# A change to a kernel

A Trainium2 kernel in raw Bass. Each change is traced through the code before it is run; then its result is given, and at the end why.

## The inputs

From the reference program:

~~~python
kernel_name = 'mk_conv_attn_hybrid_d2_conv_nchw128_r2_78ef41'
_drawn_inputs = setup_inputs
def setup_inputs(seed: int=0):
    np.random.seed(seed)
    _w = jnp.asarray
    def _rec_inputs():
        import jax
        import jax.numpy as jnp
        _gk = jax.random.key(seed)
        x = -0.0005207 + 1.001 * jax.random.normal(jax.random.fold_in(_gk, 1), (4, 64, 32, 32), jnp.float32)
        return x
    x = _rec_inputs()
    def _L0_conv_setup():
        import jax, jax.numpy as jnp
        import numpy as np
        B, C, H, W = (4, 64, 32, 32)
        MEDIA_C = 32
        key = jax.random.key(seed)
        ks = jax.random.split(key, 5)
        return {'x': jax.random.normal(ks[0], (B, C, H, W), dtype=jnp.float32), 'wq': jax.random.normal(ks[1], (MEDIA_C, C), dtype=jnp.float32) * (1.0 / np.sqrt(C)), 'wk': jax.random.normal(ks[2], (MEDIA_C, C), dtype=jnp.float32) * (1.0 / np.sqrt(C)), 'wv': jax.random.normal(ks[3], (MEDIA_C, C), dtype=jnp.float32) * (1.0 / np.sqrt(C)), 'wo': jax.random.normal(ks[4], (C, MEDIA_C), dtype=jnp.float32) * (1.0 / np.sqrt(MEDIA_C))}
    _L0_conv_all = _L0_conv_setup()
    _L0_conv_in = {k: v for k, v in _L0_conv_all.items() if k in ('wq', 'wk', 'wv', 'wo')}
    del _L0_conv_all
    def _L1_attn_setup():
        import jax, jax.numpy as jnp
        import numpy as np
        key = jax.random.key(seed)
        inputs = jax.random.normal(key, (4, 2048, 64), dtype=jnp.float32)
        return {'inputs': inputs}
    _L1_attn_all = _L1_attn_setup()
    _L1_attn_in = {k: v for k, v in _L1_attn_all.items() if k in ()}
    del _L1_attn_all
    def _L1_ffn_setup():
        import jax, jax.numpy as jnp
        import numpy as np
        B, N, D, C, E, K = (8, 4096, 64, 64, 8, 2)
        key = jax.random.key(seed)
        k0, k1, k2 = jax.random.split(key, 3)
        x = jax.random.normal(k0, (B, N, D), dtype=jnp.float32)
        router_w = jax.random.normal(k1, (D, E), dtype=jnp.float32) * 0.05
        router_b = jnp.zeros((E,), dtype=jnp.float32)
        expert_w = jax.random.normal(k2, (E, D, C), dtype=jnp.float32) * (1.0 / np.sqrt(D))
        expert_b = jnp.zeros((E, C), dtype=jnp.float32)
        return {'x': x, 'router_w': router_w, 'router_b': router_b, 'expert_w': expert_w, 'expert_b': expert_b}
    _L1_ffn_all = _L1_ffn_setup()
    _L1_ffn_in = {k: v for k, v in _L1_ffn_all.items() if k in ('router_w', 'router_b', 'expert_w', 'expert_b')}
    del _L1_ffn_all
    return {'x': x, 'L0_conv_wq': _L0_conv_in['wq'], 'L0_conv_wk': _L0_conv_in['wk'], 'L0_conv_wv': _L0_conv_in['wv'], 'L0_conv_wo': _L0_conv_in['wo'], 'L1_ffn_router_w': _L1_ffn_in['router_w'], 'L1_ffn_router_b': _L1_ffn_in['router_b'], 'L1_ffn_expert_w': _L1_ffn_in['expert_w'], 'L1_ffn_expert_b': _L1_ffn_in['expert_b']}
def setup_inputs(seed=0):
    import zlib
    import numpy as np
    out = dict(_drawn_inputs(seed))
    spreads = {'L1_ffn_router_b': (0.0, 0.1), 'L1_ffn_expert_b': (0.0, 0.274)}
    factors = {}
    for name, (base, spread) in spreads.items():
        noise = np.random.default_rng([zlib.crc32(name.encode()), seed]).standard_normal(out[name].shape)
        drawn = base * np.exp(spread * noise) if base else spread * noise
        out[name] = jnp.asarray(drawn.astype(out[name].dtype))
    for name, factor in factors.items():
        out[name] = (out[name] * factor).astype(out[name].dtype)
    return out
~~~

## The kernel

This version passes the check below. Parts that the changes do not touch are left out, as marked.

~~~python
from contextlib import ExitStack
import concourse.bass as bass
from concourse import mybir
ALU = mybir.AluOpType
ACT = mybir.ActivationFunctionType
AX = mybir.AxisListType
F32 = mybir.dt.float32
F32R = mybir.dt.float32r
F16 = mybir.dt.float16
P = 128
B, C, N, M, E = 4, 64, 1024, 32, 8
CHUNK = 512
T = N // P
EPS = 1e-5
ONE = M
ROW = 3 * M
ROOT_C = float(C) ** 0.5
SHIFT = float(C) / 2
RING = 3
ON_POOL = [0, 2]
ON_VECTOR = 3
SUM_ORDER = [1, 0, 3, 2]
MX_AT = [[], [0], [1, 2], [3], [4, 5], [6, 7], [], []]
FIRST = (["w3", "q", "k", "vx"] + [f"mx{i}" for i in range(T)] + ["mrow"] + [f"st{j}" for j in range(T)]
         + ["q+", "k+", "po", "vx+"])
BODY = []
LAST = []
for j in range(T):
    BODY += ["mrow"] * (j == 7) + [f"s{j}"] + [f"mx{i}" for i in MX_AT[j]] + ["yT-"] * (j == 5)
    LAST += [f"s{j}"]
for j in range(T):
    BODY += [f"st{j}"] + {5: ["wT"], 7: ["rt"]}.get(j, [])
BODY = [(name, n % RING) for n, name in enumerate(BODY)]
BODY += [("q+", 1), ("k+", 2), ("po", 0), ("e0", 1), ("e1", 0), ("vx+", 2), ("e3", 2), ("e2", 1)]
LAST += ["yT-", "wT", "rt", "e0", "e1", "e2", "e3"]
LAST = [(name, n % RING) for n, name in enumerate(LAST)]
FIRST = [(name, n % RING) for n, name in enumerate(FIRST)]
def chunk(h):
    return slice(h * CHUNK, (h + 1) * CHUNK)
def use(uses, name):
    return [n for n, _ in uses].index(name)
def last_use(uses, buf):
    return ([n for n, b in uses if b == buf] or [None])[-1]
def col(tile):
    return (tile % 2) * CHUNK + (tile // 2) * P
def build(nc, x, wq, wk, wv, wo, rw, rb, ew, eb, out):
    ctx = ExitStack()
    with ctx:
        def sb(name, shape, dt=F32):
            return ctx.enter_context(nc.sbuf_tensor(name, shape, dt))
        def sem(name):
            return ctx.enter_context(nc.semaphore(name))
        ident = sb("ident", [P, P])
# ... lines 54 to 56 left out
        minus_half = sb("minus_half", [P, T])
        shift = sb("shift", [P, 1])
        ramp = sb("ramp", [P, T, E])
# ... lines 60 to 67 left out
        e1 = sb("e1", [P, E * C], F32R)
        e2 = sb("e2", [P, E * C], F32R)
        r_in = sb("r_in", [P, E])
        r12 = sb("r12", [P, 2, E], F32R)
        rb_all = sb("rb_all", [P, E])
# ... lines 73 to 86 left out
        prob2 = sb("prob2", [P, 2, N])
        agg = sb("agg", [P, CHUNK])
        rinv1 = sb("rinv1", [P, T])
        tok1 = sb("tok1", [P, T, C])
# ... lines 91 to 96 left out
        zst = sb("zst", [P, N], F16)
        zsw = sb("zsw", [P, N], F16)
        rsum2 = sb("rsum2", [P, T])
        rinv2 = sb("rinv2", [P, T])
        att2 = sb("att2", [P, CHUNK])
        tok2 = sb("tok2", [P, T, C])
        odiv = sb("odiv", [P, T, C])
        stats2 = sb("stats2", [P, T, 6])
        sm2 = sb("sm2", [P, 7, T])
        cen2 = sb("cen2", [P, T, C])
        wdup = sb("wdup", [P, T, 2, C])
        wst = sb("wst", [P, N], F32R)
        lg_1 = sb("lg_1", [P, T, E])
        lg = sb("lg", [P, T, E])
        top8 = sb("top8", [P, T, E])
        cand = sb("cand", [P, 2, T, E])
        cand2 = sb("cand2", [P, T, E])
        landing = sb("landing", [P, 1])
        pick1 = sb("pick1", [P, T, E])
        pick2 = sb("pick2", [P, T, E])
        gm = sb("gm", [P, 7, T])
        gate = sb("gate", [P, 2 * T, E])
# ... lines 119 to 127 left out
        ring = ctx.enter_context(nc.psum_tensor("ring", [P, RING, 2, CHUNK], F32))
        acc1 = ctx.enter_context(nc.psum_tensor("acc1", [P, CHUNK], F32))
        acc2 = ctx.enter_context(nc.psum_tensor("acc2", [P, CHUNK], F32))
        s_fill = sem("ring_filled")
# ... lines 132 to 173 left out
        s_p2 = sem("probs2_ready")
        s_av2 = sem("att2_summed")
        s_att2 = sem("att2_ready")
        s_o = sem("att2_turned")
        s_oT = sem("att2_read")
        s_t2 = sem("rinv2_ready")
        s_tk2 = sem("tok2_ready")
        s_ln2 = sem("ln2_step")
        s_ve2 = sem("var2_ready")
        s_cen2 = sem("centered2_ready")
        s_rs2 = sem("rstd2_ready")
        s_wT = sem("w_transposed")
        s_w = sem("w_ready")
        s_wr = sem("w_rounded")
        s_ws = sem("w_split")
        s_lg1 = sem("logits_first_part")
        s_lg = sem("logits_ready")
        s_top = sem("top2_step")
        s_gap = sem("logit_gap_ready")
        s_eg = sem("gap_exp_ready")
        s_gate = sem("gates_ready")
        s_gT = sem("gates_turned")
        s_gt = sem("gates_transposed")
# ... lines 197 to 204 left out
        s_y = sem("y_ready")
        s_ob = sem("out_ready")
        s_out = sem("out_stored")
        s_ob_free = sem("ob_free")
        RELEASE = {"w3": (s_wts, 3, 3), "q": (s_qks, 2, 2), "k": (s_qks, 2, 4), "vx": (s_vx, 2, 2),
                   "q+": (s_qf, 1, 1), "k+": (s_kf, 1, 1), "vx+": (s_vx, 2, 4),
                   "mrow": (s_mrow, 2, 2), "po": (s_po, 1, 1),
                   "wT": (s_ws, 2, 2), "rt": (s_lg, 1, 1), "yT-": (s_ob, 1, 2)}
        RELEASE.update({f"mx{i}": (s_mx, T, i + 1) for i in range(T)})
        RELEASE.update({f"st{j}": (s_p1, T, j + 1) for j in range(T)})
        RELEASE.update({f"s{j}": (s_p2, T, j + 1) for j in range(T)})
        RELEASE.update({f"e{g}": (s_prod, T // 2, T // 2 + g + 1) for g in range(T // 2)})
        NEXT = {"q+", "k+", "vx+", "mrow", "po"} | {f"mx{i}" for i in range(T)} | {f"st{j}" for j in range(T)}
        def release(name, part, i):
            s, per, at = RELEASE[name]
            image = i + (part == "body" and name in NEXT) - (name == "yT-")
            return s, image * per + at
        def place(part, name, i):
            uses = {"first": FIRST, "body": BODY, "last": LAST}[part]
            idx = use(uses, name)
            k = uses[idx][1]
            before = last_use(uses[:idx], k)
            if part == "first":
                return k, idx, (before, "first", 0) if before else None
            if part == "body":
                before = (before, "body", i) if before else (last_use(BODY, k), "body", i - 1)
                return k, len(FIRST) + i * len(BODY) + idx, before
            before = (before, "last", B - 1) if before else (last_use(BODY, k), "body", B - 2)
            return k, len(FIRST) + (B - 1) * len(BODY) + idx, before
# ... lines 234 to 236 left out
            def then(self, instruction):
                self.n += 1
                instruction.then_inc(self.s, 1)
                self.engine.wait_ge(self.s, self.base + self.n)
            def end(self):
                assert self.n == self.per, (self.n, self.per)
# ... lines 243 to 280 left out
        def _(pool):
# ... lines 282 to 300 left out
            pool.wait_ge(s_pool, 3)
            pool.affine_select(out=tile_mask[:, :], in_=tile_mask[:, :], compare_op=ALU.is_ge, fill=0.0, base=E - 1,
                               pattern=[[E, T]], channel_multiplier=-1).then_inc(s_const, 1)
            def rstd(b, s_ve, s_rs, sm):
                pool.wait_ge(s_ve, b + 1)
                pool.tensor_tensor(sm[:, 3, :], sm[:, 2, :], minus_half[:, :], ALU.pow).then_inc(s_rs, 1)
            def split_x(b, slot):
                pool.wait_ge(s_xr, b + 2)
                first = xst[C:P, :]
                pool.tensor_tensor(first, slot, first.bitcast(F32), ALU.subtract).then_inc(s_xs, 1)
                pool.wait_ge(s_xs, b + 2)
            def split_q(b):
# ... lines 313 to 328 left out
            def residual(b, tree):
                tree.then(pool.tensor_tensor(yres[:, :, :], ysum[:, :, :], tok2[:, :, :], ALU.add))
                pool.wait_ge(s_gbs, b + 2)
                pool.tensor_tensor(y[:, :, :], yres[:, :, :], ybias[:, :, :], ALU.add).then_inc(s_y, 1)
# ... lines 333 to 350 left out
                residual(i, tree)
                tree.end()
            b = B - 1
            rstd(b, s_ve2, s_rs2, sm2)
            for n, g in enumerate(ON_POOL):
                pool.wait_ge(s_prod, (T // 2) * (b + 1) + g + 1)
                pool.tensor_tensor(half[:, :, :, :], prod[:, g, 0:E // 2], prod[:, g, E // 2:E], ALU.add).then_inc(s_half, 1)
                pool.wait_ge(s_half, (T // 2) * (b + 1) + n + 1)
                pool.tensor_tensor(quart[:, :, :, :], half[:, 0:E // 4], half[:, E // 4:E // 2], ALU.add).then_inc(s_tree, 1)
                pool.wait_ge(s_tree, b * (2 * (T // 2) + 1) + n + 1)
                pool.tensor_tensor(ysum[:, 2 * g:2 * g + 2, :], quart[:, 0], quart[:, 1], ALU.add).then_inc(s_tail, 1)
                pool.wait_ge(s_tail, n + 1)
        @block.tensor
        def _(pe):
            def take(part, name, i):
                k, _, before = place(part, name, i)
                if before:
                    pe.wait_ge(*release(*before))
                return ring[:, k]
            def flat(buf):
                return buf.rearrange("p a n -> p (a n)")
# ... lines 372 to 415 left out
            def weigh(acc, stationary, prob, j, s_p, s_sum, b):
                pe.wait_ge(s_p, T * b + j + 1)
                for h in range(2):
                    mm = pe.matmul(acc[h * C:(h + 1) * C, :], stationary[:, j, :], prob[:, j % 2, h * CHUNK:(h + 1) * CHUNK],
                                   start=(j == 0), stop=(j == T - 1))
                if j == T - 1:
                    mm.then_inc(s_sum, 1)
# ... lines 423 to 430 left out
            def u_transposed(b):
                pe.wait_ge(s_gbs, b + 1)
                pe.wait_ge(s_uh, b + 1)
                pe.wait_ge(s_u, b + 1)
                for which, bank in ((1, acc2), (0, acc1)):
                    for tile in range(T):
                        c = col(tile)
                        mm = pe.transpose(bank[:, :].bitcast(F16)[:, c:c + P],
                                          uhl[:, tile, which:which + 2, :].rearrange("p a c -> p (a c)"), ident_h[:, :])
                    mm.then_inc(s_uT, 1)
            def scores2(part, i, b, j):
                buf = take(part, f"s{j}", i)
                if j == 0:
                    pe.wait_ge(s_z, 2 * (b + 1))
                z = zst[:, col(j):col(j) + P]
                for h in range(2):
                    pe.matmul(buf[:, h, :], z, zst[:, h * CHUNK:(h + 1) * CHUNK], start=True, stop=False)
                    mm = pe.matmul(buf[:, h, :], z, zsw[:, h * CHUNK:(h + 1) * CHUNK], start=False, stop=True)
                mm.then_inc(s_fill, 1)
            y_flat = y[:, :, :].rearrange("p t c -> p (t c)")
            def back_transposed(part, i, name, src, s_src, value):
                buf = take(part, name, i)
                pe.wait_ge(s_src, value)
                for t in range(4):
                    mm = pe.transpose(buf[:, 0, t * P:(t + 1) * P], src[:, t * P:(t + 1) * P], ident[:, :])
                mm.then_inc(s_fill, 1)
            def att2_transposed(b):
                pe.wait_ge(s_att2, b + 1)
                for t in range(4):
                    mm = pe.transpose(acc2[:, t * P:(t + 1) * P], att2[:, t * P:(t + 1) * P], ident[:, :])
                mm.then_inc(s_o, 1)
            def w_transposed(part, i, b):
                buf = take(part, "wT", i)
                for h in range(2):
                    pe.wait_ge(s_w, 2 * b + h + 1)
                    for tile in range(h, T, 2):
                        c = col(tile)
                        mm = pe.transpose(flat(buf)[:, c:c + P], wdup[:, tile].rearrange("p a c -> p (a c)"), ident[:, :])
                    mm.then_inc(s_fill if h else s_wT, 1)
            def route(part, i, b):
                buf = take(part, "rt", i)
                pe.wait_ge(s_ws, 2 * (b + 1))
                for tile in range(T):
                    toks = wst[:, col(tile):col(tile) + P]
                    mm = pe.matmul(buf[:, 0, tile * 2 * E:(tile + 1) * 2 * E], toks, r12[:, :, :].rearrange("p a e -> p (a e)"),
                                   start=True, stop=True)
                mm.then_inc(s_fill, 1)
            def experts(part, i, b, g):
                buf = take(part, f"e{g}", i)
                for h in range(2):
                    toks = wst[:, col(2 * g + h):col(2 * g + h) + P]
                    pe.matmul(buf[:, h, :], toks, e1[:, :], start=True, stop=False)
                    mm = pe.matmul(buf[:, h, :], toks, e2[:, :], start=False, stop=True)
                mm.then_inc(s_fill, 1)
            def gates_transposed(b):
                pe.wait_ge(s_oT, b + 1)
                pe.wait_ge(s_gate, b + 1)
                pe.transpose(acc2[:, 0:P], gate[:, :, :].rearrange("p t e -> p (t e)"), ident[:, :]).then_inc(s_gT, 1)
# ... lines 489 to 492 left out
            def keep_clock(n):
                for _ in range(n):
                    pe.matmul(acc1[:, :], filler[:, 0:P], filler[:, :], start=True, stop=True)
# ... lines 496 to 564 left out
                u_transposed(i + 1)
                experts("body", i, i, 2)
            b = B - 1
            for j in range(T):
                scores2("last", b, b, j)
                if j:
                    weigh(acc2, u, prob2, j - 1, s_p2, s_av2, b)
            weigh(acc2, u, prob2, T - 1, s_p2, s_av2, b)
            att2_transposed(b)
            back_transposed("last", b, "yT-", y_flat, s_y, b + 1)
            keep_clock(26)
            w_transposed("last", b, b)
            keep_clock(4)
            route("last", b, b)
            experts("last", b, b, 0)
            experts("last", b, b, 1)
            experts("last", b, b, 2)
            keep_clock(8)
            gates_transposed(b)
            keep_clock(5)
            experts("last", b, b, 3)
            pe.wait_ge(s_tk2, B)
            pe.wait_ge(s_gt, B)
            for t in SUM_ORDER:
                part_sum = (acc1, acc2)[t // 2][:, t % 2 * P:(t % 2 + 1) * P]
# ... lines 590 to 606 left out
        def _(act):
            def filled(part, name, i):
                k, n, _ = place(part, name, i)
                act.wait_ge(s_fill, n + 1)
                return ring[:, k]
            def flat(buf):
                return buf.rearrange("p a n -> p (a n)")
            def round_x(slot):
                act.activation(xst[:, :], slot, ACT.Copy).then_inc(s_xr, 1)
# ... lines 616 to 633 left out
            def exp2(part, i, j):
                act.activation(prob2[:, j % 2, :], flat(filled(part, f"s{j}", i)), ACT.Exp, bias=shift[:, :],
                               accum_out=rsum2[:, j:j + 1]).then_inc(s_p2, 1)
            def copy_sums(dst, src, s_sum, b, s_ready):
                act.wait_ge(s_sum, b + 1)
                act.activation(dst, src, ACT.Copy).then_inc(s_ready, 1)
            def copy_high(b):
                act.wait_ge(s_un, b + 1)
                act.activation(uhl[:, :, 2, :], u[:, :, :], ACT.Copy).then_inc(s_uh, 1)
            def stack_swapped(b):
                act.wait_ge(s_uT, 2 * b + 1)
                act.activation(zsw[:, :], acc2[:, :].bitcast(F16), ACT.Copy).then_inc(s_z, 1)
            def round_w(part, i, b):
                k, used, _ = place(part, "wT", i)
                for h in range(2):
                    if h:
                        act.wait_ge(s_fill, used + 1)
                    else:
                        act.wait_ge(s_wT, b + 1)
                    act.activation(wst[:, h * CHUNK:(h + 1) * CHUNK], ring[:, k, h, :], ACT.Copy).then_inc(s_wr, 1)
            def gap_exp(b):
                act.wait_ge(s_gap, b + 1)
                act.activation(gm[:, 3, :], gm[:, 2, :], ACT.Exp).then_inc(s_eg, 1)
            def copy_gates(b):
                act.wait_ge(s_gT, b + 1)
                act.activation(gate_t[:, :], acc2[0:T * E, 0:P], ACT.Copy).then_inc(s_gt, 1)
            def result(part, name, i, image):
                buf = filled(part, name, i)
                act.wait_ge(s_ob_free, image + 1)
                act.activation(ob[:, :], buf[:, 0, :], ACT.Copy).then_inc(s_ob, 1)
# ... lines 664 to 720 left out
                copy_high(i + 1)
                stack_swapped(i + 1)
            b = B - 1
            for j in range(T):
                exp2("last", b, j)
            copy_sums(att2[:, :], acc2[:, :], s_av2, b, s_att2)
            result("last", "yT-", b, b)
            round_w("last", b, b)
            gap_exp(b)
            copy_gates(b)
            act.wait_ge(s_ob_free, B + 1)
            for half_sum in range(2):
                act.wait_ge(s_yT, 2 * (half_sum + 1))
                cols = slice(half_sum * CHUNK // 2, (half_sum + 1) * CHUNK // 2)
                act.activation(ob[:, cols], (acc1, acc2)[half_sum][:, 0:CHUNK // 2], ACT.Copy).then_inc(s_ob, 1)
        @block.vector
        def _(dve):
            def filled(part, name, i):
                k, n, _ = place(part, name, i)
                dve.wait_ge(s_fill, n + 1)
                return ring[:, k]
            def flat(buf):
                return buf.rearrange("p a n -> p (a n)")
            def wide(a, n):
                return a.unsqueeze(2).to_broadcast([P, T, n])
            def row_max(part, i, tile):
                dve.tensor_reduce(rowmax[:, tile:tile + 1], flat(filled(part, f"mx{tile}", i)), AX.X, ALU.max).then_inc(s_mx, 1)
            def negate_max(b):
                dve.wait_ge(s_mx, T * (b + 1))
                hi = nmax[:, :, ROW:ROW + 1]
                rm = rowmax[:, :].unsqueeze(2)
                dve.tensor_scalar(hi, rm, -1.0, None, ALU.mult).then_inc(s_nm, 1)
                dve.wait_ge(s_nm, 2 * b + 1)
                dve.scalar_tensor_tensor(out=nmax[:, :, ROW + 1:ROW + 2], in0=rm, scalar=-1.0, in1=hi.bitcast(F32),
                                         op0=ALU.mult, op1=ALU.subtract).then_inc(s_nm, 1)
# ... lines 756 to 758 left out
            def tokens1(part, i, b):
# ... lines 760 to 764 left out
                dve.tensor_tensor(tdiv[:, :, :].rearrange("p (a t) c -> p a t c", a=2), po[:, :, :, 0:C],
                                  r4.to_broadcast([P, 2, 4, C]), ALU.mult).then_inc(s_po, 1)
                dve.wait_ge(s_po, b + 1)
                dve.wait_ge(s_vx, 2 * b + 2)
                dve.tensor_tensor(tok1[:, :, :], tdiv[:, :, :], xt[:, :, :], ALU.add).then_inc(s_tk1, 1)
            def norm_stats(tok, s_tok, stats, sm, cen, s_ln, s_ve, s_cen, b):
                dve.wait_ge(s_tok, b + 1)
                ln = Steps(dve, s_ln, 3, b)
                for tile in range(T):
                    last = dve.bn_stats(stats[:, tile, :], tok[:, tile, :])
                ln.then(last)
                mean_e, var_e, mean_o, var_o = (stats[:, :, k] for k in (1, 2, 4, 5))
                dve.tensor_tensor(sm[:, 0, :], mean_e, mean_o, ALU.subtract)
                dve.scalar_tensor_tensor(out=sm[:, 4, :], in0=var_e, scalar=C * EPS, in1=var_o, op0=ALU.add, op1=ALU.add)
                ln.then(dve.tensor_tensor(sm[:, 1, :], mean_e, mean_o, ALU.add))
                dve.scalar_tensor_tensor(out=sm[:, 5, :], in0=sm[:, 0, :], scalar=C / 4.0, in1=sm[:, 0, :],
                                         op0=ALU.mult, op1=ALU.mult)
                ln.then(dve.tensor_scalar(sm[:, 6, :], sm[:, 1, :], -ROOT_C / 2, None, ALU.mult))
                ln.end()
                dve.tensor_tensor(sm[:, 2, :], sm[:, 4, :], sm[:, 5, :], ALU.add).then_inc(s_ve, 1)
                dve.scalar_tensor_tensor(out=cen[:, :, :], in0=tok[:, :, :], scalar=ROOT_C, in1=wide(sm[:, 6, :], C),
                                         op0=ALU.mult, op1=ALU.add).then_inc(s_cen, 1)
            def normalize1(b):
                dve.wait_ge(s_cen1, b + 1)
                dve.wait_ge(s_rs1, b + 1)
                dve.tensor_tensor(u[:, :, :], cen1[:, :, :], wide(sm1[:, 3, :], C), ALU.mult).then_inc(s_un, 1)
                dve.wait_ge(s_un, b + 1)
                dve.tensor_copy(uhl[:, :, 0, :], u[:, :, :]).then_inc(s_uh1, 1)
                dve.wait_ge(s_uh1, b + 1)
                dve.tensor_tensor(uhl[:, :, 1, :], u[:, :, :], uhl[:, :, 0, :], ALU.subtract).then_inc(s_u, 1)
# ... lines 795 to 797 left out
            def tokens2(b):
                dve.wait_ge(s_p2, T * (b + 1))
                dve.reciprocal(rinv2[:, :], rsum2[:, :]).then_inc(s_t2, 1)
                dve.wait_ge(s_t2, b + 1)
                dve.wait_ge(s_o, b + 1)
                dve.tensor_tensor(odiv[:, :, :], acc2[:, :].rearrange("p (t c) -> p t c", c=C), wide(rinv2[:, :], C),
                                  ALU.mult).then_inc(s_oT, 1)
                dve.wait_ge(s_oT, b + 1)
                dve.wait_ge(s_y, b + 1)
                dve.tensor_tensor(tok2[:, :, :], odiv[:, :, :], tok1[:, :, :], ALU.add).then_inc(s_tk2, 1)
            def normalize2(b):
                dve.wait_ge(s_cen2, b + 1)
                dve.wait_ge(s_rs2, b + 1)
                for h in range(2):
                    tiles = slice(h, T, 2)
                    shape = [P, T // 2, 2, C]
                    dve.tensor_tensor(wdup[:, tiles, :, :], cen2[:, tiles, :].unsqueeze(2).to_broadcast(shape),
                                      sm2[:, 3, tiles].unsqueeze(2).unsqueeze(3).to_broadcast(shape), ALU.mult).then_inc(s_w, 1)
            def split_w(part, i, b):
                k, _, _ = place(part, "wT", i)
                for h in range(2):
                    dve.wait_ge(s_wr, 2 * b + h + 1)
                    lo = wst[C:P, h * CHUNK:(h + 1) * CHUNK]
                    dve.tensor_tensor(lo, ring[C:P, k, h, :], lo.bitcast(F32), ALU.subtract).then_inc(s_ws, 1)
            def top2(part, i, b):
                buf = filled(part, "rt", i)
                parts = buf[:, 0, 0:2 * T * E].rearrange("p (t a e) -> p t a e", a=2, e=E)
                dve.tensor_tensor(lg_1[:, :, :], parts[:, :, 0, :],
                                  rb_all[:, :].unsqueeze(1).to_broadcast([P, T, E]), ALU.add).then_inc(s_lg1, 1)
                dve.wait_ge(s_lg1, b + 1)
                dve.tensor_tensor(lg[:, :, :], parts[:, :, 1, :], lg_1[:, :, :], ALU.add).then_inc(s_lg, 1)
                dve.wait_ge(s_lg, b + 1)
                top = Steps(dve, s_top, 9, b)
                dve.tensor_copy(landing[:, :], lg[:, 0, 0:1])
                for tile in range(T):
                    last = dve.max(top8[:, tile, :], lg[:, tile, :])
                top.then(last)
                dve.tensor_tensor(gm[:, 2, :], top8[:, :, 1], top8[:, :, 0], ALU.subtract).then_inc(s_gap, 1)
                both = lg[:, :, :].unsqueeze(1).to_broadcast([P, 2, T, E])
                top.then(dve.tensor_tensor(cand[:, :, :, :], both, top8[:, :, 0:2].rearrange("p t n -> p n t").unsqueeze(3)
                                           .to_broadcast([P, 2, T, E]), ALU.is_equal))
                top.then(dve.tensor_tensor(cand[:, :, :, :], cand[:, :, :, :],
                                           ramp[:, :, :].unsqueeze(1).to_broadcast([P, 2, T, E]), ALU.mult))
                top.then(dve.tensor_reduce(gm[:, 0, :], cand[:, 0, :, :], AX.X, ALU.max))
                top.then(dve.tensor_tensor(pick1[:, :, :], cand[:, 0, :, :], wide(gm[:, 0, :], E), ALU.is_equal))
                dve.scalar_tensor_tensor(out=cand2[:, :, :], in0=pick1[:, :, :], scalar=-2.0 * E, in1=cand[:, 1, :, :],
                                         op0=ALU.mult, op1=ALU.add)
                dve.wait_ge(s_eg, b + 1)
                top.then(dve.tensor_scalar(gm[:, 4, :], gm[:, 3, :], 1.0, None, ALU.add))
                dve.tensor_reduce(gm[:, 1, :], cand2[:, :, :], AX.X, ALU.max)
                top.then(dve.reciprocal(gm[:, 5, :], gm[:, 4, :]))
                dve.tensor_tensor(pick2[:, :, :], cand2[:, :, :], wide(gm[:, 1, :], E), ALU.is_equal)
                top.then(dve.tensor_tensor(gm[:, 6, :], gm[:, 3, :], gm[:, 5, :], ALU.mult))
                dve.tensor_tensor(pick2[:, :, :], pick2[:, :, :], wide(gm[:, 6, :], E), ALU.mult)
                top.then(dve.tensor_tensor(pick1[:, :, :], pick1[:, :, :], wide(gm[:, 5, :], E), ALU.mult))
                top.end()
                dve.tensor_tensor(gate[:, 0:T, :], pick1[:, :, :], pick2[:, :, :], ALU.add).then_inc(s_gate, 1)
            def weigh_experts(part, i, b, g):
                buf = filled(part, f"e{g}", i)
                if g == 0:
                    dve.wait_ge(s_gate, b + 1)
                dve.wait_ge(s_half, (T // 2) * b + g + 1)
                gates = gate[:, 2 * g:2 * g + 2, :].unsqueeze(3).to_broadcast([P, 2, E, C])
                dve.tensor_tensor(prod[:, g].rearrange("p e h c -> p h e c"), buf.rearrange("p h (e c) -> p h e c", c=C),
                                  gates, ALU.mult).then_inc(s_prod, 1)
# ... lines 863 to 923 left out
                weigh_experts("body", i, i, 2)
                weigh_experts("body", i, i, 3)
            b = B - 1
            tokens2(b)
            norm_stats(tok2, s_tk2, stats2, sm2, cen2, s_ln2, s_ve2, s_cen2, b)
            normalize2(b)
            split_w("last", b, b)
            top2("last", b, b)
            for g in range(T // 2):
                weigh_experts("last", b, b, g)
            t = ON_VECTOR
            dve.wait_ge(s_prod, (T // 2) * B + t + 1)
            dve.tensor_reduce(ysum[:, 2 * t:2 * t + 2, :], prod[:, t].rearrange("p e h c -> p h c e"), AX.X,
                              ALU.add).then_inc(s_tail_v, 1)
_INS = ["x", "L0_conv_wq", "L0_conv_wk", "L0_conv_wv", "L0_conv_wo", "L1_ffn_router_w", "L1_ffn_router_b",
        "L1_ffn_expert_w", "L1_ffn_expert_b"]
def kernel(**inputs):
# ... lines 941 to 946 left out
    for name in _INS:
        a = _np.ascontiguousarray(inputs[name])
        arrays[f"in_{name}"] = a
        args.append(nc.dram_tensor(f"in_{name}", a.shape, _mybir.dt.from_np(a.dtype), kind="ExternalInput").ap())
    shape = inputs["x"].shape
    args.append(nc.dram_tensor("out_0", shape, _mybir.dt.float32, kind="ExternalOutput").ap())
# ... lines 953 to 955 left out
~~~

## The check

Each version is built for the chip and then run in the instruction-level simulator with its race detector on. The run must end, and the outputs must be finite and agree with the reference within bounds. A version can fail by a data race, a semaphore race, a deadlock, NaN or inf, wrong values, a read of memory that it has not written, or a refusal by the build. The simulator fills memory that was never written with NaN and refuses most reads of bytes that still belong to an earlier tile.

## Change 1, to the kernel above

~~~diff
--- before.py
+++ after.py
@@ -24,19 +24,25 @@
 FIRST = (["w3", "q", "k", "vx"] + [f"mx{i}" for i in range(T)] + ["mrow"] + [f"st{j}" for j in range(T)]
          + ["q+", "k+", "po", "vx+"])
 BODY = []
-LAST = []
+PARTS = [(j, None) for j in range(T // 2)] + [(j, a) for a in range(2) for j in range(T // 2, T)]
+LAST = [f"s{n}" for n in range(len(PARTS))]
 for j in range(T):
     BODY += ["mrow"] * (j == 7) + [f"s{j}"] + [f"mx{i}" for i in MX_AT[j]] + ["yT-"] * (j == 5)
-    LAST += [f"s{j}"]
 for j in range(T):
     BODY += [f"st{j}"] + {5: ["wT"], 7: ["rt"]}.get(j, [])
 BODY = [(name, n % RING) for n, name in enumerate(BODY)]
 BODY += [("q+", 1), ("k+", 2), ("po", 0), ("e0", 1), ("e1", 0), ("vx+", 2), ("e3", 2), ("e2", 1)]
-LAST += ["yT-", "wT", "rt", "e0", "e1", "e2", "e3"]
+LAST += ["yT-", "wT", "rt2", "e0", "e1", "e2", "e3"]
 LAST = [(name, n % RING) for n, name in enumerate(LAST)]
 FIRST = [(name, n % RING) for n, name in enumerate(FIRST)]
 def chunk(h):
     return slice(h * CHUNK, (h + 1) * CHUNK)
+def half_cols(buf, a):
+    return buf.rearrange("p (h n) -> p h n", h=2)[:, :, a * CHUNK // 2:(a + 1) * CHUNK // 2]
+def half_tiles(a):
+    return slice(a * T // 2, (a + 1) * T // 2)
+def by_chunk(bank):
+    return bank.rearrange("p (h n) -> p h n", h=2)
 def use(uses, name):
     return [n for n, _ in uses].index(name)
 def last_use(uses, buf):
@@ -97,6 +103,7 @@
         zst = sb("zst", [P, N], F16)
         zsw = sb("zsw", [P, N], F16)
         rsum2 = sb("rsum2", [P, T])
+        rsum_half = sb("rsum_half", [P, 2, T // 2])
         rinv2 = sb("rinv2", [P, T])
         att2 = sb("att2", [P, CHUNK])
         tok2 = sb("tok2", [P, T, C])
@@ -176,6 +183,8 @@
         s_att2 = sem("att2_ready")
         s_o = sem("att2_turned")
         s_oT = sem("att2_read")
+        s_rsum = sem("last_sums_ready")
+        s_rt = sem("routed")
         s_t2 = sem("rinv2_ready")
         s_tk2 = sem("tok2_ready")
         s_ln2 = sem("ln2_step")
@@ -209,10 +218,10 @@
         RELEASE = {"w3": (s_wts, 3, 3), "q": (s_qks, 2, 2), "k": (s_qks, 2, 4), "vx": (s_vx, 2, 2),
                    "q+": (s_qf, 1, 1), "k+": (s_kf, 1, 1), "vx+": (s_vx, 2, 4),
                    "mrow": (s_mrow, 2, 2), "po": (s_po, 1, 1),
-                   "wT": (s_ws, 2, 2), "rt": (s_lg, 1, 1), "yT-": (s_ob, 1, 2)}
+                   "wT": (s_ws, 2, 2), "rt": (s_lg, 1, 1), "rt2": (s_lg, 1, 2), "yT-": (s_ob, 1, 2)}
         RELEASE.update({f"mx{i}": (s_mx, T, i + 1) for i in range(T)})
         RELEASE.update({f"st{j}": (s_p1, T, j + 1) for j in range(T)})
-        RELEASE.update({f"s{j}": (s_p2, T, j + 1) for j in range(T)})
+        RELEASE.update({f"s{n}": (s_p2, T, n + 1) for n in range(len(PARTS))})
         RELEASE.update({f"e{g}": (s_prod, T // 2, T // 2 + g + 1) for g in range(T // 2)})
         NEXT = {"q+", "k+", "vx+", "mrow", "po"} | {f"mx{i}" for i in range(T)} | {f"st{j}" for j in range(T)}
         def release(name, part, i):
@@ -301,9 +310,9 @@
             pool.wait_ge(s_pool, 3)
             pool.affine_select(out=tile_mask[:, :], in_=tile_mask[:, :], compare_op=ALU.is_ge, fill=0.0, base=E - 1,
                                pattern=[[E, T]], channel_multiplier=-1).then_inc(s_const, 1)
-            def rstd(b, s_ve, s_rs, sm):
+            def rstd(b, s_ve, s_rs, sm, tiles=slice(0, T)):
                 pool.wait_ge(s_ve, b + 1)
-                pool.tensor_tensor(sm[:, 3, :], sm[:, 2, :], minus_half[:, :], ALU.pow).then_inc(s_rs, 1)
+                pool.tensor_tensor(sm[:, 3, tiles], sm[:, 2, tiles], minus_half[:, tiles], ALU.pow).then_inc(s_rs, 1)
             def split_x(b, slot):
                 pool.wait_ge(s_xr, b + 2)
                 first = xst[C:P, :]
@@ -351,7 +360,8 @@
                 residual(i, tree)
                 tree.end()
             b = B - 1
-            rstd(b, s_ve2, s_rs2, sm2)
+            for a in range(2):
+                rstd(b + a, s_ve2, s_rs2, sm2, half_tiles(a))
             for n, g in enumerate(ON_POOL):
                 pool.wait_ge(s_prod, (T // 2) * (b + 1) + g + 1)
                 pool.tensor_tensor(half[:, :, :, :], prod[:, g, 0:E // 2], prod[:, g, E // 2:E], ALU.add).then_inc(s_half, 1)
@@ -565,25 +575,73 @@
                 u_transposed(i + 1)
                 experts("body", i, i, 2)
             b = B - 1
-            for j in range(T):
-                scores2("last", b, b, j)
-                if j:
-                    weigh(acc2, u, prob2, j - 1, s_p2, s_av2, b)
-            weigh(acc2, u, prob2, T - 1, s_p2, s_av2, b)
-            att2_transposed(b)
+            def scores2_part(n):
+                j, a = PARTS[n]
+                if a is None:
+                    scores2("last", b, b, j)
+                    return
+                buf = take("last", f"s{n}", b)
+                z = zst[:, col(j):col(j) + P]
+                for h in range(2):
+                    lo = h * CHUNK + a * CHUNK // 2
+                    to = buf[:, 0, h * CHUNK // 2:(h + 1) * CHUNK // 2]
+                    pe.matmul(to, z, zst[:, lo:lo + CHUNK // 2], start=True, stop=False)
+                    mm = pe.matmul(to, z, zsw[:, lo:lo + CHUNK // 2], start=False, stop=True)
+                mm.then_inc(s_fill, 1)
+            def weigh_part(n):
+                j, part_a = PARTS[n]
+                pe.wait_ge(s_p2, T * b + n + 1)
+                for a in range(2) if part_a is None else (part_a,):
+                    for h in range(2):
+                        lo = h * CHUNK + a * CHUNK // 2
+                        mm = pe.matmul((acc2, acc1)[a][h * C:(h + 1) * C, 0:CHUNK // 2], u[:, j, :],
+                                       prob2[:, n % 2, lo:lo + CHUNK // 2], start=(j == 0), stop=(j == T - 1))
+                if j == T - 1:
+                    mm.then_inc(s_av2, 1)
+            def att2_turned(a):
+                pe.wait_ge(s_att2, b + a + 1)
+                for t in (2 * a, 2 * a + 1):
+                    to = CHUNK // 2 + t % 2 * P
+                    mm = pe.transpose((acc2, acc1)[a][:, to:to + P], att2[:, t * P:(t + 1) * P], ident[:, :])
+                mm.then_inc(s_o, 1)
+            def w_turned(a):
+                buf = take("last", "wT", b) if a == 0 else ring[:, place("last", "wT", b)[0]]
+                pe.wait_ge(s_w, 2 * b + a + 1)
+                for tile in range(a * T // 2, (a + 1) * T // 2):
+                    to = tile % 2 * CHUNK // 2 + tile // 2 % 2 * P
+                    mm = pe.transpose(buf[:, a, to:to + P], wdup[:, tile].rearrange("p a c -> p (a c)"), ident[:, :])
+                mm.then_inc(s_fill if a else s_wT, 1)
+            def route_half(a):
+                buf = take("last", "rt2", b) if a == 0 else ring[:, place("last", "rt2", b)[0]]
+                pe.wait_ge(s_ws, 2 * b + a + 1)
+                for tile in range(a * T // 2, (a + 1) * T // 2):
+                    mm = pe.matmul(buf[:, a, tile * 2 * E:(tile + 1) * 2 * E], wst[:, col(tile):col(tile) + P],
+                                   r12[:, :, :].rearrange("p a e -> p (a e)"), start=True, stop=True)
+                mm.then_inc(s_fill if a else s_rt, 1)
+            for n in range(len(PARTS)):
+                scores2_part(n)
+                if n:
+                    weigh_part(n - 1)
+                if n == T + 1:
+                    att2_turned(0)
+            weigh_part(len(PARTS) - 1)
+            att2_turned(1)
             back_transposed("last", b, "yT-", y_flat, s_y, b + 1)
-            keep_clock(26)
-            w_transposed("last", b, b)
+            pe.wait_ge(s_oT, b + 2)
             keep_clock(4)
-            route("last", b, b)
+            w_turned(0)
+            keep_clock(4)
+            route_half(0)
+            keep_clock(4)
+            w_turned(1)
             experts("last", b, b, 0)
             experts("last", b, b, 1)
+            route_half(1)
+            keep_clock(10)
             experts("last", b, b, 2)
-            keep_clock(8)
-            gates_transposed(b)
-            keep_clock(5)
             experts("last", b, b, 3)
-            pe.wait_ge(s_tk2, B)
+            pe.wait_ge(s_tk2, b + 2)
+            gates_transposed(b + 1)
             pe.wait_ge(s_gt, B)
             for t in SUM_ORDER:
                 part_sum = (acc1, acc2)[t // 2][:, t % 2 * P:(t % 2 + 1) * P]
@@ -651,9 +709,9 @@
                     else:
                         act.wait_ge(s_wT, b + 1)
                     act.activation(wst[:, h * CHUNK:(h + 1) * CHUNK], ring[:, k, h, :], ACT.Copy).then_inc(s_wr, 1)
-            def gap_exp(b):
+            def gap_exp(b, tiles=slice(0, T)):
                 act.wait_ge(s_gap, b + 1)
-                act.activation(gm[:, 3, :], gm[:, 2, :], ACT.Exp).then_inc(s_eg, 1)
+                act.activation(gm[:, 3, tiles], gm[:, 2, tiles], ACT.Exp).then_inc(s_eg, 1)
             def copy_gates(b):
                 act.wait_ge(s_gT, b + 1)
                 act.activation(gate_t[:, :], acc2[0:T * E, 0:P], ACT.Copy).then_inc(s_gt, 1)
@@ -721,12 +779,31 @@
                 copy_high(i + 1)
                 stack_swapped(i + 1)
             b = B - 1
-            for j in range(T):
-                exp2("last", b, j)
-            copy_sums(att2[:, :], acc2[:, :], s_av2, b, s_att2)
+            def att2_copied(a):
+                cols = slice(a * CHUNK // 2, (a + 1) * CHUNK // 2)
+                copy_sums(att2[:, cols], (acc2, acc1)[a][:, 0:CHUNK // 2], s_av2, b + a, s_att2)
+            def round_half(a):
+                k, used, _ = place("last", "wT", b)
+                if a:
+                    act.wait_ge(s_fill, used + 1)
+                else:
+                    act.wait_ge(s_wT, b + 1)
+                act.activation(half_cols(wst[:, :], a), by_chunk(ring[:, k, a, :]), ACT.Copy).then_inc(s_wr, 1)
+            for n, (j, a) in enumerate(PARTS):
+                if a is None:
+                    exp2("last", b, j)
+                else:
+                    buf = filled("last", f"s{n}", b)
+                    act.activation(half_cols(prob2[:, n % 2, :], a), by_chunk(buf[:, 0, :]), ACT.Exp, bias=shift[:, :],
+                                   accum_out=rsum_half[:, a, j - T // 2:j - T // 2 + 1]).then_inc(s_p2, 1)
+                if n == T:
+                    att2_copied(0)
+            att2_copied(1)
             result("last", "yT-", b, b)
-            round_w("last", b, b)
-            gap_exp(b)
+            round_half(0)
+            gap_exp(b, half_tiles(0))
+            round_half(1)
+            gap_exp(b + 1, half_tiles(1))
             copy_gates(b)
             act.wait_ge(s_ob_free, B + 1)
             for half_sum in range(2):
@@ -742,7 +819,7 @@
             def flat(buf):
                 return buf.rearrange("p a n -> p (a n)")
             def wide(a, n):
-                return a.unsqueeze(2).to_broadcast([P, T, n])
+                return a.unsqueeze(2).to_broadcast([P, a.shape[-1], n])
             def row_max(part, i, tile):
                 dve.tensor_reduce(rowmax[:, tile:tile + 1], flat(filled(part, f"mx{tile}", i)), AX.X, ALU.max).then_inc(s_mx, 1)
             def negate_max(b):
@@ -767,22 +844,22 @@
                 dve.wait_ge(s_po, b + 1)
                 dve.wait_ge(s_vx, 2 * b + 2)
                 dve.tensor_tensor(tok1[:, :, :], tdiv[:, :, :], xt[:, :, :], ALU.add).then_inc(s_tk1, 1)
-            def norm_stats(tok, s_tok, stats, sm, cen, s_ln, s_ve, s_cen, b):
+            def norm_stats(tok, s_tok, stats, sm, cen, s_ln, s_ve, s_cen, b, tiles=slice(0, T)):
                 dve.wait_ge(s_tok, b + 1)
                 ln = Steps(dve, s_ln, 3, b)
-                for tile in range(T):
+                for tile in range(tiles.start, tiles.stop):
                     last = dve.bn_stats(stats[:, tile, :], tok[:, tile, :])
                 ln.then(last)
-                mean_e, var_e, mean_o, var_o = (stats[:, :, k] for k in (1, 2, 4, 5))
-                dve.tensor_tensor(sm[:, 0, :], mean_e, mean_o, ALU.subtract)
-                dve.scalar_tensor_tensor(out=sm[:, 4, :], in0=var_e, scalar=C * EPS, in1=var_o, op0=ALU.add, op1=ALU.add)
-                ln.then(dve.tensor_tensor(sm[:, 1, :], mean_e, mean_o, ALU.add))
-                dve.scalar_tensor_tensor(out=sm[:, 5, :], in0=sm[:, 0, :], scalar=C / 4.0, in1=sm[:, 0, :],
-                                         op0=ALU.mult, op1=ALU.mult)
-                ln.then(dve.tensor_scalar(sm[:, 6, :], sm[:, 1, :], -ROOT_C / 2, None, ALU.mult))
+                mean_e, var_e, mean_o, var_o = (stats[:, tiles, k] for k in (1, 2, 4, 5))
+                diff, total, scaled, vars_sum, diff_sq, shift_by = (sm[:, k, tiles] for k in (0, 1, 2, 4, 5, 6))
+                dve.tensor_tensor(diff, mean_e, mean_o, ALU.subtract)
+                dve.scalar_tensor_tensor(out=vars_sum, in0=var_e, scalar=C * EPS, in1=var_o, op0=ALU.add, op1=ALU.add)
+                ln.then(dve.tensor_tensor(total, mean_e, mean_o, ALU.add))
+                dve.scalar_tensor_tensor(out=diff_sq, in0=diff, scalar=C / 4.0, in1=diff, op0=ALU.mult, op1=ALU.mult)
+                ln.then(dve.tensor_scalar(shift_by, total, -ROOT_C / 2, None, ALU.mult))
                 ln.end()
-                dve.tensor_tensor(sm[:, 2, :], sm[:, 4, :], sm[:, 5, :], ALU.add).then_inc(s_ve, 1)
-                dve.scalar_tensor_tensor(out=cen[:, :, :], in0=tok[:, :, :], scalar=ROOT_C, in1=wide(sm[:, 6, :], C),
+                dve.tensor_tensor(scaled, vars_sum, diff_sq, ALU.add).then_inc(s_ve, 1)
+                dve.scalar_tensor_tensor(out=cen[:, tiles, :], in0=tok[:, tiles, :], scalar=ROOT_C, in1=wide(shift_by, C),
                                          op0=ALU.mult, op1=ALU.add).then_inc(s_cen, 1)
             def normalize1(b):
                 dve.wait_ge(s_cen1, b + 1)
@@ -820,38 +897,44 @@
                     lo = wst[C:P, h * CHUNK:(h + 1) * CHUNK]
                     dve.tensor_tensor(lo, ring[C:P, k, h, :], lo.bitcast(F32), ALU.subtract).then_inc(s_ws, 1)
             def top2(part, i, b):
-                buf = filled(part, "rt", i)
-                parts = buf[:, 0, 0:2 * T * E].rearrange("p (t a e) -> p t a e", a=2, e=E)
-                dve.tensor_tensor(lg_1[:, :, :], parts[:, :, 0, :],
-                                  rb_all[:, :].unsqueeze(1).to_broadcast([P, T, E]), ALU.add).then_inc(s_lg1, 1)
+                choose(b, filled(part, "rt", i)[:, 0, :], slice(0, T))
+            def choose(b, bank, tiles, meanwhile=None):
+                n = tiles.stop - tiles.start
+                parts = bank[:, tiles.start * 2 * E:tiles.stop * 2 * E].rearrange("p (t a e) -> p t a e", a=2, e=E)
+                dve.tensor_tensor(lg_1[:, tiles, :], parts[:, :, 0, :],
+                                  rb_all[:, :].unsqueeze(1).to_broadcast([P, n, E]), ALU.add).then_inc(s_lg1, 1)
                 dve.wait_ge(s_lg1, b + 1)
-                dve.tensor_tensor(lg[:, :, :], parts[:, :, 1, :], lg_1[:, :, :], ALU.add).then_inc(s_lg, 1)
+                dve.tensor_tensor(lg[:, tiles, :], parts[:, :, 1, :], lg_1[:, tiles, :], ALU.add).then_inc(s_lg, 1)
                 dve.wait_ge(s_lg, b + 1)
                 top = Steps(dve, s_top, 9, b)
-                dve.tensor_copy(landing[:, :], lg[:, 0, 0:1])
-                for tile in range(T):
+                dve.tensor_copy(landing[:, :], lg[:, tiles.start, 0:1])
+                for tile in range(tiles.start, tiles.stop):
                     last = dve.max(top8[:, tile, :], lg[:, tile, :])
                 top.then(last)
-                dve.tensor_tensor(gm[:, 2, :], top8[:, :, 1], top8[:, :, 0], ALU.subtract).then_inc(s_gap, 1)
-                both = lg[:, :, :].unsqueeze(1).to_broadcast([P, 2, T, E])
-                top.then(dve.tensor_tensor(cand[:, :, :, :], both, top8[:, :, 0:2].rearrange("p t n -> p n t").unsqueeze(3)
-                                           .to_broadcast([P, 2, T, E]), ALU.is_equal))
-                top.then(dve.tensor_tensor(cand[:, :, :, :], cand[:, :, :, :],
-                                           ramp[:, :, :].unsqueeze(1).to_broadcast([P, 2, T, E]), ALU.mult))
-                top.then(dve.tensor_reduce(gm[:, 0, :], cand[:, 0, :, :], AX.X, ALU.max))
-                top.then(dve.tensor_tensor(pick1[:, :, :], cand[:, 0, :, :], wide(gm[:, 0, :], E), ALU.is_equal))
-                dve.scalar_tensor_tensor(out=cand2[:, :, :], in0=pick1[:, :, :], scalar=-2.0 * E, in1=cand[:, 1, :, :],
-                                         op0=ALU.mult, op1=ALU.add)
+                largest, second, gap, gap_exp, norm, gate1, gate2 = (gm[:, k, tiles] for k in range(7))
+                p1, p2 = pick1[:, tiles, :], pick2[:, tiles, :]
+                c1, c2 = cand[:, 0, tiles, :], cand2[:, tiles, :]
+                dve.tensor_tensor(gap, top8[:, tiles, 1], top8[:, tiles, 0], ALU.subtract).then_inc(s_gap, 1)
+                both = lg[:, tiles, :].unsqueeze(1).to_broadcast([P, 2, n, E])
+                top.then(dve.tensor_tensor(cand[:, :, tiles, :], both, top8[:, tiles, 0:2].rearrange("p t n -> p n t")
+                                           .unsqueeze(3).to_broadcast([P, 2, n, E]), ALU.is_equal))
+                top.then(dve.tensor_tensor(cand[:, :, tiles, :], cand[:, :, tiles, :],
+                                           ramp[:, tiles, :].unsqueeze(1).to_broadcast([P, 2, n, E]), ALU.mult))
+                if meanwhile:
+                    meanwhile()
+                top.then(dve.tensor_reduce(largest, c1, AX.X, ALU.max))
+                top.then(dve.tensor_tensor(p1, c1, wide(largest, E), ALU.is_equal))
+                dve.scalar_tensor_tensor(out=c2, in0=p1, scalar=-2.0 * E, in1=cand[:, 1, tiles, :], op0=ALU.mult, op1=ALU.add)
                 dve.wait_ge(s_eg, b + 1)
-                top.then(dve.tensor_scalar(gm[:, 4, :], gm[:, 3, :], 1.0, None, ALU.add))
-                dve.tensor_reduce(gm[:, 1, :], cand2[:, :, :], AX.X, ALU.max)
-                top.then(dve.reciprocal(gm[:, 5, :], gm[:, 4, :]))
-                dve.tensor_tensor(pick2[:, :, :], cand2[:, :, :], wide(gm[:, 1, :], E), ALU.is_equal)
-                top.then(dve.tensor_tensor(gm[:, 6, :], gm[:, 3, :], gm[:, 5, :], ALU.mult))
-                dve.tensor_tensor(pick2[:, :, :], pick2[:, :, :], wide(gm[:, 6, :], E), ALU.mult)
-                top.then(dve.tensor_tensor(pick1[:, :, :], pick1[:, :, :], wide(gm[:, 5, :], E), ALU.mult))
+                top.then(dve.tensor_scalar(norm, gap_exp, 1.0, None, ALU.add))
+                dve.tensor_reduce(second, c2, AX.X, ALU.max)
+                top.then(dve.reciprocal(gate1, norm))
+                dve.tensor_tensor(p2, c2, wide(second, E), ALU.is_equal)
+                top.then(dve.tensor_tensor(gate2, gap_exp, gate1, ALU.mult))
+                dve.tensor_tensor(p2, p2, wide(gate2, E), ALU.mult)
+                top.then(dve.tensor_tensor(p1, p1, wide(gate1, E), ALU.mult))
                 top.end()
-                dve.tensor_tensor(gate[:, 0:T, :], pick1[:, :, :], pick2[:, :, :], ALU.add).then_inc(s_gate, 1)
+                dve.tensor_tensor(gate[:, tiles, :], p1, p2, ALU.add).then_inc(s_gate, 1)
             def weigh_experts(part, i, b, g):
                 buf = filled(part, f"e{g}", i)
                 if g == 0:
@@ -924,13 +1007,55 @@
                 weigh_experts("body", i, i, 2)
                 weigh_experts("body", i, i, 3)
             b = B - 1
-            tokens2(b)
-            norm_stats(tok2, s_tk2, stats2, sm2, cen2, s_ln2, s_ve2, s_cen2, b)
-            normalize2(b)
-            split_w("last", b, b)
-            top2("last", b, b)
-            for g in range(T // 2):
-                weigh_experts("last", b, b, g)
+            def tokens2_half(a):
+                tiles = half_tiles(a)
+                if a == 0:
+                    dve.wait_ge(s_p2, T * b + T // 2)
+                else:
+                    dve.wait_ge(s_p2, T * b + len(PARTS))
+                    dve.tensor_tensor(rsum2[:, tiles], rsum_half[:, 0, :], rsum_half[:, 1, :], ALU.add).then_inc(s_rsum, 1)
+                    dve.wait_ge(s_rsum, 1)
+                dve.reciprocal(rinv2[:, tiles], rsum2[:, tiles]).then_inc(s_t2, 1)
+                dve.wait_ge(s_t2, b + a + 1)
+                dve.wait_ge(s_o, b + a + 1)
+                dve.tensor_tensor(odiv[:, tiles, :], (acc2, acc1)[a][:, CHUNK // 2:CHUNK].rearrange("p (t c) -> p t c", c=C),
+                                  wide(rinv2[:, tiles], C), ALU.mult).then_inc(s_oT, 1)
+                dve.wait_ge(s_oT, b + a + 1)
+                dve.wait_ge(s_y, b + 1)
+                dve.tensor_tensor(tok2[:, tiles, :], odiv[:, tiles, :], tok1[:, tiles, :], ALU.add).then_inc(s_tk2, 1)
+            def stats_half(a):
+                norm_stats(tok2, s_tk2, stats2, sm2, cen2, s_ln2, s_ve2, s_cen2, b + a, half_tiles(a))
+            def normalize2_half(a):
+                dve.wait_ge(s_cen2, b + a + 1)
+                dve.wait_ge(s_rs2, b + a + 1)
+                tiles, shape = half_tiles(a), [P, T // 2, 2, C]
+                dve.tensor_tensor(wdup[:, tiles, :, :], cen2[:, tiles, :].unsqueeze(2).to_broadcast(shape),
+                                  sm2[:, 3, tiles].unsqueeze(2).unsqueeze(3).to_broadcast(shape), ALU.mult).then_inc(s_w, 1)
+            def split_w_half(a):
+                k, _, _ = place("last", "wT", b)
+                dve.wait_ge(s_wr, 2 * b + a + 1)
+                lo = half_cols(wst[C:P, :], a)
+                dve.tensor_tensor(lo, by_chunk(ring[C:P, k, a, :]), lo.bitcast(F32), ALU.subtract).then_inc(s_ws, 1)
+            def choose_half(a, meanwhile=None):
+                k, used, _ = place("last", "rt2", b)
+                if a:
+                    dve.wait_ge(s_fill, used + 1)
+                else:
+                    dve.wait_ge(s_rt, 1)
+                choose(b + a, ring[:, k, a, :], half_tiles(a), meanwhile)
+            tokens2_half(0)
+            stats_half(0)
+            tokens2_half(1)
+            normalize2_half(0)
+            stats_half(1)
+            split_w_half(0)
+            choose_half(0, lambda: normalize2_half(1))
+            weigh_experts("last", b, b, 0)
+            split_w_half(1)
+            choose_half(1, lambda: weigh_experts("last", b, b, 1))
+            dve.wait_ge(s_gate, b + 2)
+            weigh_experts("last", b, b, 2)
+            weigh_experts("last", b, b, 3)
             t = ON_VECTOR
             dve.wait_ge(s_prod, (T // 2) * B + t + 1)
             dve.tensor_reduce(ysum[:, 2 * t:2 * t + 2, :], prod[:, t].rearrange("p e h c -> p h c e"), AX.X,
~~~

### Trace

1. Hunks in order.
 - Module level: `PARTS` and a new `LAST` (names s0..s11, `rt2` for `rt`), with helpers `half_cols`, `half_tiles`, `by_chunk`.
 - Buffers and semaphores: SBUF `rsum_half`, semaphores `s_rsum` and `s_rt`.
 - `RELEASE`: gains `rt2` -> (s_lg, 1, 2) and s0..s11 on `s_p2`.
 - Pool: `rstd` takes tiles and is called twice for the last image.
 - PE tail: `scores2_part`, `weigh_part`, `att2_turned`, `w_turned`, `route_half`, and a new order of experts, route and gates.
 - Scalar tail: `att2_copied`, `round_half`, split exps, two `gap_exp`.
 - Vector: `wide`, `norm_stats` and `choose` by tiles; halved tail with `meanwhile` callbacks.

2. Ring layout of the tail. T = 8, so `PARTS` is (0..3, None), (4..7, 0), (4..7, 1): 12 entries. `LAST` has 19 uses with buffer n % 3: s0..s11 at 0..11, `yT-` 12 in buffer 0, `wT` 13 in buffer 1, `rt2` 14 in buffer 2, `e0` 15 in 0, `e1` 16 in 1, `e2` 17 in 2, `e3` 18 in 0. Let F = len(FIRST) + 3·len(BODY), the fills before the tail. `filled` and the hand-written waits use F + idx + 1.

3. Do scores and probabilities stay ordered? Scores n = 0 takes its buffer from BODY's last use. n = 3 waits for s0 through `s_p2` >= 8b+1, n = 7 for s4 (8b+5), n = 11 for s8 (8b+9). `exp` n writes `prob2[:, n % 2]` after fill n, and scores n is issued after `weigh_part(n - 2)`. The Trainium skill's TensorE page states that MATMULs start and complete in program order, so the reads of n - 2 are over. The twelve increments bring `s_p2` to 8b+12, which `tokens2_half(1)` waits for.

4. Are the half-width sums sound in PSUM? Parts 0..3 write acc2 and acc1 columns 0:256; parts 4..7 write acc2 only, parts 8..11 acc1 only. `start=(j == 0)` occurs once for each bank and partition half h, and the halves lie in different quadrants. `att2_turned(0)` overwrites acc2 columns 256:512 after `pe.wait_ge(s_att2, b + a + 1)`, so the scalar read of acc2 has ended. Its later reader is the vector engine, which waits `s_o` >= b+1, while PE works on acc1. Transposing att2 columns t gives tiles 2t and 2t+1, so a = 0 yields tiles 0..3, matching `half_tiles(0)`. Closed.

5. Can the middle block stall? `att2_copied(0)` follows exp 8 and needs `s_av2` from weigh 7, which PE issues after scores 8. `att2_turned(0)` follows weigh 8. Neither waits on the other's later work. `tokens2_half(1)` needs `s_o` b+2 from `att2_turned(1)`, issued after weigh 11. PE's `pe.wait_ge(s_oT, b + 2)` is then met, and it also protects acc1 from `keep_clock`. Pool's rstd(b+1) needs `s_ve2` b+2 from `stats_half(1)`, which needs `s_tk2`. This block runs through.

6. First half of routing. PE: `w_turned(0)` takes buffer 1 after s10, waits `s_w` 2b+1, increments `s_wT`. Scalar rounds columns 0..255 of each chunk, which are tiles 0..3 under `col`. The vector split gives `s_ws` = 2b+1. `route_half(0)` takes buffer 2 after s11 and increments `s_rt`. `choose_half(0)` proceeds, and its callback `normalize2_half(1)` gives `s_w` = 2b+2, so `w_turned(1)` runs in bank 1 of buffer 1 while bank 0 belongs to the split. `gap_exp(b)` comes before `round_half(1)` on the scalar queue, so `s_eg` b+1 arrives. `choose(b)` makes nine `top.then` calls, as `Steps` expects. `s_gate` reaches b+1.

7. Now the fill counts. Two uses increment something other than `s_fill` on their first half: `mm.then_inc(s_fill if a else s_wT, 1)` and `mm.then_inc(s_fill if a else s_rt, 1)`. After s0..s11 the count is F+12, after `yT-` F+13, after `w_turned(1)` F+14. PE's next lines are `experts("last", b, b, 0)`, `experts("last", b, b, 1)`, and only then `route_half(1)`. So `e0` raises the count to F+15, `e1` to F+16 and `rt2` to F+17. The list order is `rt2`, `e0`, `e1`. Does that mismatch matter?

8. The vector engine, after `choose_half(0)`, executes `weigh_experts("last", b, b, 0)`. Its `filled` computes idx 15 and waits `s_fill` >= F+16. With experts 0 done the count is F+15. The next increment must come from experts 1. The value of F itself is no doubt here: the scalar's tail waits use the same numbering, and the earlier uses contribute one fill each for the passing version's last waits to work.

9. What does experts 1 wait for? `take("last", "e1", b)` finds buffer 1. The last use of buffer 1 among `uses[:16]` is `wT` at 13 (buffer 1's s10 is earlier). `release` gives (s_ws, 2b+2), so PE waits for both splits. With b = 3 that is `s_ws` >= 8, and the value is 7.

10. Who supplies the eighth increment? Only `split_w_half(1)`, whose line stands after `weigh_experts("last", b, b, 0)` in the vector program. It is not in a callback: `choose_half(0, ...)` passes `normalize2_half(1)` alone, and `choose_half(1, ...)` comes later. Vector waits are in queue order, so the split is not reached while `s_fill` >= F+16 is unmet.

11. Could any other instruction raise `s_fill` to F+16? PE is the filler, and `route_half(1)` lies behind the blocked experts 1 in its program; besides, its wait also wants `s_ws` 2b+2. Scalar and Pool increment no `s_fill` in the printed tail. Hence vector waits on PE's experts 1 and PE waits on vector's second split: a closed cycle, independent of timing.

12. Remaining places. If it ran further, `choose_half(1)` would wait F+15, a count that e0 already meets, so the wait would not cover `route_half(1)`; that read is never reached. `rsum_half` columns are written by parts 4..11 before `s_p2` 8b+12. `e2` needs `s_lg` b+2, supplied by `choose(b + 1)`, also unreached. Scalar waits at `gap_exp(b + 1)` for `s_gap`, behind the same stop. Left-out bodies such as `expert_bias` and `sum_pair` do not enter the cycle.

13. Weighing. The score, softmax and first-routing parts close. The stall of steps 8 to 10 is met on every schedule, before the under-strength wait for `rt2` could expose a race. The forecast is a deadlock in the last image, with PE stopped at experts 1 and the vector engine at the fill of `e0`.

Verdict before the run: it deadlocks (chance of passing: 3 in 100).

### Result

The version deadlocked.

~~~text
DeadlockException: Deadlock detected!
simulate(): machine quiescent with 45 timeline(s) still parked — deadlock:
  core 0 I-1018: parked on SemWait { wait: SyncWait { sync_type: semaphore, id: 162, ant_name: Some("w_split"), wait_mode: sem_ge_imm, wait_value: Some(8), wait_reg: None }, receive_overhead_ns: 29 }
  core 0 I-1036: parked on DeviceAc
~~~

## Trying a fix

Steps 7 to 10 found this. The message's `w_split` wait for 8 is PE's take of `e1`, 2·3+2. The second parked line is cut. `LAST` must count fills as `e0`, `e1`, `rt2` while keeping buffers; that also corrects step 12's `rt2` wait.

~~~diff
--- before.py
+++ after.py
@@ -33,6 +33,7 @@
 BODY = [(name, n % RING) for n, name in enumerate(BODY)]
 BODY += [("q+", 1), ("k+", 2), ("po", 0), ("e0", 1), ("e1", 0), ("vx+", 2), ("e3", 2), ("e2", 1)]
-LAST += ["yT-", "wT", "rt2", "e0", "e1", "e2", "e3"]
+LAST += ["yT-", "wT"]
 LAST = [(name, n % RING) for n, name in enumerate(LAST)]
+LAST += [("e0", 0), ("e1", 1), ("rt2", 2), ("e2", 2), ("e3", 0)]
 FIRST = [(name, n % RING) for n, name in enumerate(FIRST)]
 def chunk(h):
~~~

`e0` now waits F+15, met before `e1`, so the second split runs and frees buffer 1. `e1` waits F+16 and `rt2` F+17, matching PE's order. Buffers and predecessors stay: s11 before `rt2`, `rt2` before `e2`, `e0` before `e3`. No buffer or semaphore is added. The main risk is a later race or deadlock in the halved tail, whose end has not run and whose final sums are partly left out. Chance of passing: 88 in 100.

The patched version passed the check.

The run confirms that the build and the simulator accept the patched version; it was not run on a chip. The patch cures the fault: each tail wait now names its own fill, with buffers and predecessors unchanged. It adds no wait and gives up no part of the change. The same lines also mend the weak wait in `choose_half(1)`, though no run tested that wait alone. The printed code shows no further place to mend.

## Why change 1 failed

The rule comes from the code: a consumer's `s_fill` wait in the tail equals the number of fills before the tail, plus the use's position in `LAST`, plus one. So `LAST` must follow the order in which PE raises `s_fill`. Where that differs from the order in which PE takes the buffers, the uses of any one buffer must still stand in the order of their takes, since `place` finds the predecessor in the same list. A use listed too late waits for a later fill, which stalls for good only if that fill depends on the waiting engine; a use listed too early is read on a count that does not cover it. Before the change the two orders agreed: `route("last", b, b)` made its one fill before `experts("last", b, b, 0)`, and `rt` stood before `e0`.

On a chip the same semaphore waits would never be met, so the run would hang (not run); the Trainium skill's hang-debugging page names unsatisfiable waits as a cause of hangs.

The trace in hindsight. The forecast was right, by the true cause. Steps 7 to 11 decided it, and the parked wait value in the message agrees with them. The second fault, in step 12, holds on recount: the wait in `choose_half(1)` did not cover `route_half(1)`. The patched version does not have it, since `rt2` at position 16 makes the wait F+17. The result settles the stall; the weak wait was never reached in the failing run. One clause of step 6 is wrong, without effect on the forecast: when `w_turned(1)` runs, the split of bank 0 is already over, because `route_half(0)`, which stands before it on PE, waits for `s_ws` 2b+1. Step 8 took F as sound from the passing kernel's numbering, and the body's fills are partly left out; the parked wait and the patched version's pass fit that.

To carry over. When a tail is reordered and waits are computed from a use list, compare the list's order with the order of the final fill increments, especially where a use filled in halves raises another semaphore first and the shared one only after later uses.
